# A change to a kernel

A Trainium2 kernel in raw Bass. Each change is traced through the code before it is run; then its result is given, and at the end why.

## The inputs

From the reference program:

~~~python
kernel_name = 'mk_xattn_seq_d2_seqx_r8_27a5d9'
~~~

The reference program's inputs, by name, type and shape:

~~~text
x: float32 [32, 64, 512]
ctx_4096: float32 [32, 64, 512]
mask_Bx1x4096_ff1: float32 [32, 1, 512]
L0_xattn_Wq: float32 [512, 512]
L0_xattn_Aq: float32 [512, 16]
L0_xattn_Bq: float32 [16, 512]
L0_xattn_Wk: float32 [512, 128]
L0_xattn_Ak: float32 [512, 16]
L0_xattn_Bk: float32 [16, 128]
L0_xattn_Wv: float32 [512, 128]
L0_xattn_Av: float32 [512, 16]
L0_xattn_Bv: float32 [16, 128]
L0_xattn_Wo: float32 [512, 512]
L0_xattn_Ao: float32 [512, 16]
L0_xattn_Bo: float32 [16, 512]
L1_xattn_W_in: float32 [192, 64]
L1_xattn_b_in: float32 [192]
L1_xattn_W_out: float32 [64, 64]
L1_xattn_b_out: float32 [64]
~~~

## The kernel

This version passes the check below. Parts that the changes do not touch are left out, as marked.

~~~python
from contextlib import ExitStack
import concourse.bass as bass
from concourse import mybir
F32 = mybir.dt.float32
F32R = mybir.dt.float32r
BF16 = mybir.dt.bfloat16
ACT = mybir.ActivationFunctionType
ALU = mybir.AluOpType
AX_X = mybir.AxisListType.X
N, S, H = 32, 64, 512
PAIRS = N // 2
P = 128
KT = H // P
NKV, REP, HD = 8, 4, 16
R = 16
CH, NC, NH1, HD1 = 64, 8, 8, 8
QD = 32
SCALE0 = HD ** -0.5
SCALE1 = HD1 ** -0.5
LORA = 2.0
EPS = 1e-5
PARTS = 3
MROWS = 32 * PARTS
UNITS1, UNITS0 = NC, 4
UNITS = UNITS1 + UNITS0
RING = 4
LOWS = 16
LOW = LOWS * P + 2 * P + 2 * H
CONSTS = 24 + QD + 2 * S
SROWS = 3 * QD
def low_factors(t, n):
    a = t[:, n * P:(n + 1) * P]
    right = LOWS * P
    if n < 2 * KT:
        return a, t[:, right + (n % 2) * P:right + (n % 2 + 1) * P], P
    right += 2 * P + (0 if n < 3 * KT else H)
    return a, t[:, right:right + H], H
def build(nc, xT, xn, cT, cn, mask, wq, wkv, wo, low, w1, consts, folds, fold1, ones1, b1v, w1bias, out):
    with ExitStack() as ctx:
        def sb(name, shape, dt=F32):
            return ctx.enter_context(nc.sbuf_tensor(name, shape, dt))
        def ps(name, dt=F32):
            return ctx.enter_context(nc.psum_tensor(name, [P, H], dt))
        def sem(name):
            return ctx.enter_context(nc.semaphore(name))
        masked_dram = nc.dram_tensor("masked_rows", (PAIRS, 2 * NC, 2, 2 * CH), BF16, kind="Internal").ap()
        k0_dram = nc.dram_tensor("k0_parts", (2, P, 2 * S), F32, kind="Internal").ap()
        q0_dram = nc.dram_tensor("q0_parts", (2, P, REP * 2 * S), F32, kind="Internal").ap()
        wq_sb = sb("wq_sb", [P, KT, REP, P])
        wkv_sb = sb("wkv_sb", [P, KT, 2, P])
        wo_sb = sb("wo_sb", [P, REP, H])
        woh = sb("woh", [P, REP, H], F32R)
        wol = sb("wol", [P, REP, H], F32R)
        low_sb = sb("low_sb", [P, LOW])
        w1_sb = sb("w1_sb", [P, 3, P])
        consts_sb = sb("consts_sb", [P, CONSTS])
        b1v_sb = sb("b1v_sb", [S, 1])
        w1bias_sb = sb("w1bias_sb", [S, P])
        b1_sb = consts_sb[:, 0:4]
        sel0_sb = consts_sb[:, 4:12]
        selq_sb = consts_sb[:, 12:16]
        selk_sb = consts_sb[:, 16:20]
        selh_sb = consts_sb[:, 20:22]
        selg_sb = consts_sb[0:SROWS, 22:24]
        ones0_sb = consts_sb[:, 24:24 + QD]
        selr_sb = consts_sb[:, 22:24]
        w1o_sb = [consts_sb[:, 24 + QD + k * S:24 + QD + (k + 1) * S] for k in range(2)]
        folds_sb = sb("folds_sb", [P, 18, P], BF16)
        fold0_sb = folds_sb[0:MROWS, 0:16, :].rearrange("p (b r m) n -> p b r m n", b=2, r=2)
        negc_sb = folds_sb[:, 16, :]
        ident_sb = folds_sb[:, 17, :]
        fold1_sb = sb("fold1_sb", [P, 2, NC, 2, 2, CH], BF16)
        mask_sb = sb("mask_sb", [N, H])
        masked_sb = sb("masked_sb", [N, 2, NC, 2, CH], BF16)
        xT_sb = sb("xT_sb", [P, KT, P])
        cT_sb = sb("cT_sb", [P, KT, P])
        xn_sb = sb("xn_sb", [P, H])
        cn_sb = sb("cn_sb", [P, H])
        mk_sb = sb("mk_sb", [P, H])
        q0h = sb("q0h", [P, 2, REP, S], F32R)
        q0l = sb("q0l", [P, 2, REP, S], F32R)
        k0h = sb("k0h", [P, 2, S], F32R)
        k0l = sb("k0l", [P, 2, S], F32R)
        kb0h = sb("kb0h", [P, 2, NKV, S], F32R)
        qs0 = sb("qs0", [SROWS, 4, 2, REP * S], F32R)
        ks0 = sb("ks0", [SROWS, 4, 2, S])
        kx0 = sb("kx0", [SROWS, 4, 2, 2, S], F32R)
        v0b = sb("v0b", [P, 2, 4, QD])
        m0 = sb("m0", [P, 32])
        m0p = sb("m0p", [P, PARTS, 32], BF16)
        m0r = sb("m0r", [P, 2, 32])
        mT0 = sb("mT0", [MROWS, P], BF16)
        w0 = sb("w0", [P, 2, REP * S])
        rec0 = sb("rec0", [P, 2, REP * S])
        o0 = sb("o0", [P, REP, 2, S])
        o0h = sb("o0h", [P, REP, 2, S], F32R)
        o0l = sb("o0l", [P, REP, 2, S], F32R)
        q1h = sb("q1h", [P, H], F32R)
        q1l = sb("q1l", [P, H], F32R)
        k1h = sb("k1h", [P, H], F32R)
        k1l = sb("k1l", [P, H], F32R)
        qm1h = sb("qm1h", [P, NC, 4, CH], F32R)
        kb1h = sb("kb1h", [P, NC, 4, CH], F32R)
        qs1 = sb("qs1", [P, 2, H])
        ks1 = sb("ks1", [P, 2, H])
        qx1 = sb("qx1", [P, NC, 2, 4, CH], F32R)
        kx1 = sb("kx1", [P, NC, 4, CH], F32R)
        v1b = sb("v1b", [P, NC, 2, 4, QD])
        m1 = sb("m1", [P, 2, 32])
        m1p = sb("m1p", [P, 2, PARTS, 32], BF16)
        m1r = sb("m1r", [P, 2, 2, 32])
        mT1 = sb("mT1", [P, 2, P], BF16)
        odd1 = sb("odd1", [P, 2, 2, 2, CH])
        sum1 = sb("sum1", [P, 2, 4 * CH])
        rec1 = sb("rec1", [P, 2, 4 * CH])
        o1n = sb("o1n", [P, 2, 2, 2, 2, CH])
        pT = sb("pT", [P, RING, H])
        y1 = sb("y1", [P, H])
        y = sb("y", [P, H])
        z = sb("z", [P, H])
        stats = sb("stats", [P, 6])
        mv = sb("mv", [P, 2])
        vare = sb("vare", [P, 1])
        minus_half = sb("minus_half", [P, 1])
        rstd = sb("rstd", [P, 1])
        res = sb("res", [P, H])
        SN = [ps("sn0"), ps("sn1")]
        ST = [ps("st0"), ps("st1")]
        PR = [ps("pr0"), ps("pr1")]
        PV = [ps("pv0"), ps("pv1")]
        ld_first = sem("ld_first")
        ld_wkv = sem("ld_wkv")
        ld_wq = sem("ld_wq")
        ld_wo = sem("ld_wo")
        ld_mask = sem("ld_mask")
        ld_fold = sem("ld_fold")
# ... lines 137 to 139 left out
        ld_c = sem("ld_c")
        ld_cn = sem("ld_cn")
        ld_xn = sem("ld_xn")
        ld_mk = sem("ld_mk")
# ... lines 144 to 153 left out
        set_bias = sem("set_bias")
        set_wo = sem("set_wo")
        set_pool = sem("set_pool")
        set_clear = sem("set_clear")
        set_low = sem("set_low")
        pe_kv0 = sem("pe_kv0")
        pe_q0 = sem("pe_q0")
        pe_sn = sem("pe_sn")
        pe_qk1 = sem("pe_qk1")
        pe_v1 = sem("pe_v1")
        pe_mt = sem("pe_mt")
        pe_st = sem("pe_st")
        pe_pv = sem("pe_pv")
        pe_o1 = sem("pe_o1")
        pe_o0 = sem("pe_o0")
        ac_q0h = sem("ac_q0h")
        ac_k0h = sem("ac_k0h")
        ac_v0 = sem("ac_v0")
        ac_qk1h = sem("ac_qk1h")
        ac_mt = sem("ac_mt")
        ac_ex = sem("ac_ex")
        ac_v1 = sem("ac_v1")
        ac_m1 = sem("ac_m1")
        ac_odd1 = sem("ac_odd1")
        ac_w0 = sem("ac_w0")
        ac_o0h = sem("ac_o0h")
        dv_q0l = sem("dv_q0l")
        dv_k0l = sem("dv_k0l")
        dv_mx = sem("dv_mx")
        dv_p1 = sem("dv_p1")
        dv_p0 = sem("dv_p0")
        dv_qk1l = sem("dv_qk1l")
        dv_s1 = sem("dv_s1")
        dv_r1 = sem("dv_r1")
        dv_n1 = sem("dv_n1")
        dv_r0 = sem("dv_r0")
        dv_n0 = sem("dv_n0")
# ... lines 191 to 201 left out
        BANK_MM = dict(start=True, stop=True)
        block = ctx.enter_context(nc.Block())
        def after(eng, signal, count):
            if not isinstance(count, int) or count > 0:
                eng.wait_ge(signal, count)
        @block.sync
        def _(sp):
            def load_x(j):
                sp.dma_start(xT_sb[:], xT[bass.ds(j * P, P)]).then_inc(ld_x, 16)
            def load_c(j):
                sp.dma_start(cT_sb[:], cT[bass.ds(j * P, P)]).then_inc(ld_c, 16)
            def load_cn(j):
                sp.dma_start(cn_sb[:], cn[bass.ds(j * P, P), :]).then_inc(ld_cn, 16)
            def load_rows(j):
                sp.dma_start(xn_sb[:], xn[bass.ds(j * P, P), :]).then_inc(ld_xn, 16)
                for n in range(2):
                    sp.dma_start(mk_sb[n * S:(n + 1) * S, :],
                                 mask[bass.ds(j * 2 + n, 1), :].to_broadcast([S, H])).then_inc(ld_mk, 16)
            def part_out(dram, m, part, ready, j, stored):
                sp.wait_ge(ready, j + 1)
                sp.dma_start(dram[m], part).then_inc(stored, 16)
            def stack(dst, dram, order, stored, j, done):
                sp.wait_ge(stored, j * 32 + 32)
                for k, m in enumerate(order):
                    sp.dma_start(dst[k * QD:(k + 1) * QD],
                                 dram[m].rearrange("(a p) n -> p a n", a=4)).then_inc(done, 16)
            def spread_qk1(j):
                after(sp, po_m1, j * 8)
                for m, (own, other, dst) in enumerate(((q1h, q1l, qs1), (k1l, k1h, ks1))):
                    sp.wait_ge(ac_qk1h, j * 2 + m + 1)
                    sp.wait_ge(dv_qk1l, j * 2 + m + 1)
                    for n in range(2):
                        rows, moved = slice(n * S, (n + 1) * S), slice((1 - n) * S, (2 - n) * S)
                        sp.dma_start(dst[rows, n, :], own[rows, :].bitcast(F32)).then_inc(ld_qk1, 16)
                        sp.dma_start(dst[moved, n, :], other[rows, :].bitcast(F32)).then_inc(ld_qk1, 16)
            def load_masked(j):
                sp.dma_start(fold1_sb[MROWS:MROWS + PARTS].rearrange("p a c n h t -> p (a c n h t)"),
                             masked_dram[bass.ds(j, 1)].rearrange("o a n k -> o (a n k)")
                             .to_broadcast([PARTS, 4 * NC * 2 * CH])).then_inc(ld_km, 16)
            load_cn(0)
            sp.dma_start(w1_sb[:], w1).then_inc(ld_first, 16)
            sp.dma_start(consts_sb[:], consts).then_inc(ld_first, 16)
            sp.wait_ge(set_pool, 1)
# ... lines 245 to 259 left out
            for hp in range(2):
                for g in range(2):
                    sp.dma_start(fold1_sb[:, hp, g * 4:(g + 1) * 4].rearrange("p c n h t -> p (c n h t)"),
                                 fold1[:, hp]).then_inc(ld_fold, 16)
            sp.dma_start(folds_sb[:], folds).then_inc(ld_fold, 16)
            for g in range(2):
# ... lines 266 to 274 left out
            load_rows(0)
            def step(i, more, more_cn):
                if more:
                    sp.wait_ge(pe_kv0, i + 1)
                    load_c(i + 1)
# ... lines 280 to 286 left out
                part_out(q0_dram, 1, q0l[:].bitcast(F32).rearrange("p b r q -> p (b r q)"), dv_q0l, i, st_q0)
                if more:
                    sp.wait_ge(pe_q0, i + 1)
                    load_x(i + 1)
                stack(qs0[:].bitcast(F32).rearrange("p a b m -> p a (b m)"), q0_dram, (0, 1, 0), st_q0, i, ld_q0)
                if more:
                    spread_qk1(i + 1)
                after(sp, dv_out, i)
                if not isinstance(i, int) or i > 0:
                    sp.dma_start(out[bass.ds((i - 1) * P, P), :], res[:]).then_inc(st_out, 16)
                    load_rows(i)
                if more:
                    sp.wait_ge(pe_st, i * UNITS + UNITS1)
                    load_masked(i + 1)
                if more_cn:
                    sp.wait_ge(pe_v1, i + 2)
                    load_cn(i + 2)
            step(0, True, True)
            with sp.Fori(1, PAIRS - 2) as i:
                step(i, True, True)
            step(PAIRS - 2, True, False)
            step(PAIRS - 1, False, False)
            sp.wait_ge(dv_out, PAIRS)
            sp.dma_start(out[(PAIRS - 1) * P:PAIRS * P, :], res[:]).then_inc(st_out, 16)
            sp.wait_ge(st_out, 16 * PAIRS)
        @block.tensor
        def _(pe):
            mm = nc.tensor.matmul
            def project_q1(j):
                pe.wait_ge(ld_cn, j * 16 + 16)
                mm(PR[0][:], w1_sb[:, 0], cn_sb[:], **BANK_MM).then_inc(pe_qk1, 1)
            def project_k1():
                mm(PR[1][:], w1_sb[:, 1], cn_sb[:], **BANK_MM).then_inc(pe_qk1, 1)
            def project_v1(j, a, b):
                if a == 0:
                    after(pe, ac_ex, j * UNITS - 1)
                for c in range(a, b):
                    last = mm(ST[0][:, c * P:(c + 1) * P], cn_sb[:, c * P:(c + 1) * P], w1_sb[:, 2, :], **BANK_MM)
                if b == NC // 2:
                    last.then_inc(pe_v1, 1)
            pe.wait_ge(ld_first, 16 * 2)
            project_q1(0)
            project_k1()
            project_v1(0, 0, NC // 2)
            def low_product(n, bank):
                a, b, w = low_factors(low_sb, n)
                mm(bank[:, 0:w], a, b, **BANK_MM).then_inc(set_bias, 1)
            pe.wait_ge(set_low, 16)
            for n in range(3 * KT):
                if n >= 2:
                    pe.wait_ge(set_w, n - 1)
                low_product(n, SN[n % 2])
            pe.wait_ge(set_w, 3 * KT - 1)
            pe.wait_ge(ld_bias, 16 * 2)
            mm(SN[0][:, 0:1], w1bias_sb[:], b1v_sb[:], **BANK_MM).then_inc(set_bias, 1)
            pe.wait_ge(set_w, 2 * KT)
            pe.wait_ge(ld_fold, 16 * 7)
            def step(i, first, more):
                def maxima1(c):
                    if c == 0:
                        after(pe, dv_n0, i * 2 - 1)
                    elif c == 1:
                        after(pe, ac_w0, i)
                    else:
                        pe.wait_ge(dv_mx, i * UNITS + c - 1)
                    for hp in range(2):
                        o = SN[c % 2][:, hp * 256:(hp + 1) * 256]
                        mm(o, qm1h[:, c, 2 * hp:2 * hp + 2, :].rearrange("p h q -> p (h q)"),
                           kb1h[:, c].rearrange("p a t -> p (a t)"), start=(hp == 0), stop=False)
                    for hp in range(2):
                        last = mm(SN[c % 2][:, hp * 256:(hp + 1) * 256], negc_sb,
                                  fold1_sb[:, 0, c].rearrange("p n h t -> p (n h t)"), start=False, stop=(hp == 1))
                    last.then_inc(pe_sn, 1)
                def maxima0(u):
                    b, rp = u // 2, u % 2
                    pe.wait_ge(dv_mx, i * UNITS + UNITS1 + u - 1)
                    mm(SN[u % 2][:], q0h[:, b, 2 * rp:2 * rp + 2, :].rearrange("p r q -> p (r q)"),
                       kb0h[:, b].rearrange("p g t -> p (g t)"), **BANK_MM).then_inc(pe_sn, 1)
                def project_q0(r):
                    for k in range(KT):
                        last = mm(PV[1][:, r * P:(r + 1) * P], wq_sb[:, k, r, :], xT_sb[:, k, :],
                                  start=(k == 0), stop=(k == KT - 1))
                    if r == REP - 1:
                        last.then_inc(pe_q0, 1)
                pe.wait_ge(ld_c, i * 16 + 16)
                after(pe, dv_n1, i * 4 - 2)
                for k in range(KT):
                    mm(PV[0][:, 0:P], wkv_sb[:, k, 0, :], cT_sb[:, k, :], start=(k == 0), stop=(k == KT - 1))
                for k in range(KT):
                    last = mm(PV[0][:, P:2 * P], cT_sb[:, k, :], wkv_sb[:, k, 1, :], start=(k == 0),
                              stop=(k == KT - 1))
                last.then_inc(pe_kv0, 1)
                if first:
                    pe.wait_ge(set_w, 3 * KT + 1)
                pe.wait_ge(ac_m1, i * 16 + 8)
                pe.wait_ge(ld_km, i * 16 + 16)
                maxima1(0)
                if not first:
                    outputs1(i - 1)
                else:
                    pe.wait_ge(dv_qk1l, 2)
                    for n in range(2):
                        low_product(3 * KT + n, PR[n])
                maxima1(1)
                pe.wait_ge(ld_x, i * 16 + 16)
                after(pe, dv_n1, i * 4)
                project_q0(0)
                maxima1(2)
                project_q0(1)
                maxima1(3)
                project_q0(2)
                pe.wait_ge(ac_m1, i * 16 + 16)
                maxima1(4)
                if first:
                    for n in range(2, 4):
                        pe.wait_ge(set_w, 3 * KT + n)
                        low_product(3 * KT + n, PR[n % 2])
                maxima1(5)
                project_q0(3)
                maxima1(6)
                maxima1(7)
                if first:
                    pe.wait_ge(set_w, LOWS + 1)
                if more:
                    after(pe, dv_y, i)
                    project_q1(i + 1)
                if not first:
                    outputs0(i - 1, 0)
                pe.wait_ge(po_kb0, i * 2 + 1)
                pe.wait_ge(ac_q0h, i + 1)
                maxima0(0)
                maxima0(1)
                pe.wait_ge(dv_p1, i * 5 + 5)
                mt = ST[1][:].bitcast(BF16)
                for g in range(2):
                    nc.tensor.transpose(mt[0:MROWS, g * P:(g + 1) * P], m1p[:, g].rearrange("p a m -> p (a m)"),
                                        ident_sb).then_inc(pe_mt, 1)
                if not first:
                    outputs0(i - 1, 1)
                def scores1(c):
                    if c == 0:
                        pe.wait_ge(po_m1, i * 8 + 4)
                        pe.wait_ge(ac_mt, i * 3 + 2)
                        pe.wait_ge(ac_v1, i * 4 + 4)
# ... lines 431 to 434 left out
                    for n in range(2):
                        o = ST[c % 2][:, n * 256:(n + 1) * 256]
                        kh = kb1h[:, c, 2 * n:2 * n + 2, :].rearrange("p h t -> p (h t)")
                        kx = kx1[:, c, 2 * n:2 * n + 2, :].rearrange("p h t -> p (h t)")
                        mm(o, kh, qm1h[:, c].rearrange("p h q -> p (h q)"), start=(n == 0), stop=False)
                        mm(o, kx, qx1[:, c, n].rearrange("p h q -> p (h q)"), start=False, stop=False)
                    for n in range(2):
                        o = ST[c % 2][:, n * 256:(n + 1) * 256]
                        for hp in range(2):
                            last = mm(o[:, hp * P:(hp + 1) * P],
                                      fold1_sb[:, hp, c, n].rearrange("p h t -> p (h t)"),
                                      mT1[:, c // 4, :], start=False, stop=(n == 1 and hp == 1))
                    last.then_inc(pe_st, 1)
                def values1(c):
                    if c == 0:
                        pe.wait_ge(ac_v0, i * 4 + 4)
                        pe.wait_ge(dv_k0l, i + 1)
                        pe.wait_ge(dv_q0l, i + 1)
                    pe.wait_ge(ac_ex, i * UNITS + c + 1)
                    for n in range(2):
                        for h in range(4):
                            last = mm(PV[c // 4][h * QD:(h + 1) * QD,
                                                 (n * 4 + c % 4) * CH:(n * 4 + c % 4 + 1) * CH],
                                      v1b[:, c, n, h, :],
                                      pT[:, c % RING, (n * 4 + h) * CH:(n * 4 + h + 1) * CH], **BANK_MM)
                    last.then_inc(pe_pv, 1)
                for c in range(NC):
                    scores1(c)
                    if c < 2:
                        maxima0(2 + c)
                    if c == 0 and more:
                        after(pe, dv_z, i)
                        project_k1()
                    if c >= 1:
                        values1(c - 1)
                    if c == 4:
                        pe.wait_ge(dv_p0, i * 5 + 5)
                        nc.tensor.transpose(SN[0][:].bitcast(BF16)[0:MROWS, 0:P],
                                            m0p[:].rearrange("p a m -> p (a m)"), ident_sb).then_inc(pe_mt, 1)
                def scores0(u):
                    if u == 0:
                        pe.wait_ge(ac_mt, i * 3 + 3)
                        pe.wait_ge(po_kb0, i * 2 + 2)
                        pe.wait_ge(ld_q0, i * 48 + 48)
                    pe.wait_ge(ac_ex, i * UNITS + UNITS1 + u - 1)
                    b = u // 2
                    for j in range(2):
                        pair = 2 * (u % 2) + j
                        o = ST[u % 2][:, j * 256:(j + 1) * 256]
                        mm(o, kx0[:, pair, b].rearrange("p g t -> p (g t)"), qs0[:, pair, b], start=(j == 0),
                           stop=False)
                    for j in range(2):
                        pair = 2 * (u % 2) + j
                        o = ST[u % 2][:, j * 256:(j + 1) * 256]
                        for rp in range(2):
                            last = mm(o[:, rp * P:(rp + 1) * P], fold0_sb[:, b, rp, pair, :], mT0[:],
                                      start=False, stop=(j == 1 and rp == 1))
                    last.then_inc(pe_st, 1)
                def values0(u):
                    pe.wait_ge(ac_ex, i * UNITS + UNITS1 + u + 1)
                    b = u // 2
                    for j in range(2):
                        pair = 2 * (u % 2) + j
                        rows = slice(pair * QD, (pair + 1) * QD)
                        pt = pT[:, u % RING, j * 256:(j + 1) * 256]
                        mm(SN[b][rows, 0:256], v0b[:, b, pair, :], pt, **BANK_MM)
                        last = mm(SN[b][rows, 256:512], ones0_sb, pt, **BANK_MM)
                    last.then_inc(pe_pv, 1)
                scores0(0)
                values1(NC - 1)
                for u in range(1, UNITS0):
                    scores0(u)
                    values0(u - 1)
                if more:
                    project_v1(i + 1, 0, NC // 4)
                values0(UNITS0 - 1)
                if more:
                    project_v1(i + 1, NC // 4, NC // 2)
            def outputs1(j):
                pe.wait_ge(dv_n1, j * 4 + 4)
                if not isinstance(j, int) or j < PAIRS - 1:
                    pe.wait_ge(ac_qk1h, j * 2 + 4)
                    pe.wait_ge(dv_qk1l, j * 2 + 4)
                for n in range(2):
                    for odd in range(2):
                        last = mm(PR[0][n * S:(n + 1) * S].rearrange("p (g c o q) -> p o g c q", g=2, c=2, q=CH)[:, odd],
                                  w1o_sb[odd], o1n[:, :, odd, n], **BANK_MM)
                last.then_inc(pe_o1, 1)
            def outputs0(j, half):
                if half == 0:
                    pe.wait_ge(ac_o0h, j + 1)
                    pe.wait_ge(po_o0l, j + 1)
                for r in (2 * half, 2 * half + 1):
                    oh = o0h[:, r].rearrange("p b q -> p (b q)")
                    ol = o0l[:, r].rearrange("p b q -> p (b q)")
                    mm(PR[1][:], oh, woh[:, r, :], start=(r == 0), stop=False)
                    mm(PR[1][:], oh, wol[:, r, :], start=False, stop=False)
                    last = mm(PR[1][:], ol, woh[:, r, :], start=False, stop=(r == REP - 1))
                if half == 1:
                    last.then_inc(pe_o0, 1)
            step(0, True, True)
            pe.wait_ge(set_wo, 2)
            with pe.Fori(1, PAIRS - 1) as i:
                step(i, False, True)
            step(PAIRS - 1, False, False)
            outputs1(PAIRS - 1)
            pe.wait_ge(dv_n0, 2 * PAIRS)
            for k in range(REP):
                last = mm(PR[1][:], o0[:, k].rearrange("p b q -> p (b q)"), wo_sb[:, k, :], start=(k == 0),
                          stop=(k == REP - 1))
            last.then_inc(pe_o0, 1)
        @block.scalar
        def _(act):
            f = nc.scalar.activation
            def high_q1(j):
                after(act, ac_m1, j * 16)
                after(act, ld_qk1, j * 128)
                act.wait_ge(pe_qk1, j * 2 + 1)
                f(q1h[:], PR[0][:], ACT.Identity, bias=b1_sb[:, 0:1]).then_inc(ac_qk1h, 1)
            def high_k1(j):
                act.wait_ge(pe_qk1, j * 2 + 2)
                f(k1h[:], PR[1][:], ACT.Identity, bias=b1_sb[:, 1:2]).then_inc(ac_qk1h, 1)
            def mask_high1(j, group, a, b):
                chunks = slice(group * 4, group * 4 + 4)
                for m in range(a, b):
                    src, dst, sel = ((q1h, qm1h, selq_sb), (k1h, kb1h, selk_sb))[m // 4]
                    act.wait_ge(ac_qk1h, j * 2 + 2)
                    f(dst[:, chunks, m % 4, :],
                      src[:].bitcast(F32).rearrange("p (c q) -> p c q", c=NC)[:, chunks], ACT.Copy,
                      scale=sel[:, m % 4:m % 4 + 1]).then_inc(ac_m1, 1)
            def copy_v1(j):
                act.wait_ge(pe_v1, j + 1)
                for dup in range(2):
                    for odd in range(2):
                        f(v1b[dup * CH:(dup + 1) * CH, odd::2, :, :, (2 * odd + dup) * HD1:(2 * odd + dup + 1) * HD1]
                          .rearrange("p c n h d -> p c (n h) d"),
                          ST[0][odd * CH:(odd + 1) * CH].rearrange("p (c s m d) -> p c s m d", c=NC // 2, s=2,
                                                                   d=HD1)[:, :, dup], ACT.Copy).then_inc(ac_v1, 1)
            def high_o0(j):
                act.wait_ge(dv_n0, j * 2 + 2)
                f(o0h[:].rearrange("p r b q -> p (r b q)"), o0[:].rearrange("p r b q -> p (r b q)"),
                  ACT.Copy).then_inc(ac_o0h, 1)
            act.wait_ge(ld_first, 16 * 2)
            high_q1(0)
            high_k1(0)
            mask_high1(0, 0, 0, 8)
            mask_high1(0, 1, 0, 8)
            act.wait_ge(ld_v1b, 16)
            copy_v1(0)
            def step(i, first, more):
                act.wait_ge(pe_kv0, i + 1)
                after(act, ld_k0, i * 48)
                f(k0h[:].rearrange("p b t -> p (b t)"), PV[0][:, 0:P], ACT.Copy).then_inc(ac_k0h, 1)
                if first:
                    act.wait_ge(set_pool, 2)
                for dup in range(2):
                    for b in range(2):
                        f(v0b[dup * S:(dup + 1) * S, b, :, dup * HD:(dup + 1) * HD],
                          PV[0][b * S:(b + 1) * S, P + dup * S:P + (dup + 1) * S]
                          .rearrange("p (m d) -> p m d", m=4), ACT.Copy).then_inc(ac_v0, 1)
                if not first:
                    high_o0(i - 1)
                act.wait_ge(pe_q0, i + 1)
                after(act, ld_q0, i * 48)
                f(q0h[:].rearrange("p b r q -> p r b q"),
                  PV[1][:].rearrange("p (r b q) -> p r b q", r=REP, b=2), ACT.Copy).then_inc(ac_q0h, 1)
                if more:
                    high_q1(i + 1)
                mt = ST[1][:].bitcast(BF16)
                act.wait_ge(pe_mt, i * 3 + 2)
                for g in range(2):
                    f(mT1[0:MROWS, g, :], mt[0:MROWS, g * P:(g + 1) * P], ACT.Copy).then_inc(ac_mt, 1)
                def exps(u):
                    act.wait_ge(pe_st, i * UNITS + u + 1)
                    if u < RING:
                        after(act, pe_pv, i * UNITS)
                    else:
                        act.wait_ge(pe_pv, i * UNITS + u - RING + 1)
                    f(pT[:, u % RING, :], ST[u % 2][:], ACT.Exp,
                      scale=SCALE1 if u < UNITS1 else SCALE0).then_inc(ac_ex, 1)
                def odd_sums(k):
                    act.wait_ge(pe_pv, i * UNITS + 4 * k + 4)
                    after(act, dv_s1, i * 4 - 2 * (1 - k))
                    f(odd1[:, k], PV[k][:].rearrange("p (n c o q) -> p o n c q", n=2, o=2, q=CH)[:, 1], ACT.Copy,
                      scale=selr_sb[:, 0:1]).then_inc(ac_odd1, 1)
                for u in range(UNITS1):
                    exps(u)
                    if u == 4:
                        odd_sums(0)
                    if more and u == 0:
                        high_k1(i + 1)
                    if more and u >= 3:
                        a, b = ((0, 1), (1, 2), (2, 3), (3, 4), (4, 5))[u - 3]
                        mask_high1(i + 1, 0, a, b)
                    if u == 4:
                        act.wait_ge(pe_mt, i * 3 + 3)
                        f(mT0[:], SN[0][:].bitcast(BF16)[0:MROWS, 0:P], ACT.Copy).then_inc(ac_mt, 1)
                for u in range(UNITS0):
                    exps(UNITS1 + u)
                    if u == 0:
                        odd_sums(1)
                    elif more and u < UNITS0 - 1:
                        mask_high1(i + 1, 0, u + 4, u + 5)
                act.wait_ge(pe_pv, i * UNITS + UNITS)
                after(act, dv_n0, i * 2)
                f(w0[:].rearrange("p s m -> p (s m)"), SN[1][:], ACT.Copy).then_inc(ac_w0, 1)
                if more:
                    mask_high1(i + 1, 0, 7, 8)
                    copy_v1(i + 1)
# ... lines 644 to 650 left out
        def _(pool):
            g = nc.gpsimd
            g.memset(low_sb[:, 0:LOW // 2], 0.0).then_inc(set_pool, 1)
            g.memset(v0b[:], 0.0).then_inc(set_pool, 1)
            g.memset(minus_half[:], -0.5).then_inc(set_pool, 1)
            def set_out(dst, src, sel, blocks, width, done):
                shape = [src.shape[0], blocks, sel.shape[1], width]
                g.tensor_tensor(dst, src.unsqueeze(2).to_broadcast(shape),
                                sel.unsqueeze(1).unsqueeze(3).to_broadcast(shape), ALU.mult).then_inc(done, 1)
            def set_low1(j, group):
                chunks = slice(group * 4, group * 4 + 4)
                pool.wait_ge(ld_qk1, j * 128 + 128)
                for n in range(2):
                    set_out(qx1[:, chunks, n], qs1[:, n].rearrange("p (c q) -> p c q", c=NC)[:, chunks], selq_sb,
                            4, CH, po_m1)
                for n in range(2):
                    set_out(kx1[:, chunks, 2 * n:2 * n + 2],
                            ks1[:, n].rearrange("p (c t) -> p c t", c=NC)[:, chunks], selh_sb, 4, CH, po_m1)
            pool.wait_ge(ld_first, 16 * 2)
            pool.wait_ge(set_pool, 3)
            def low_o0(j):
                pool.wait_ge(ac_o0h, j + 1)
                g.tensor_tensor(o0l[:], o0[:], o0h[:].bitcast(F32), ALU.subtract).then_inc(po_o0l, 1)
            def residual(j):
                pool.wait_ge(ld_xn, j * 16 + 16)
                pool.wait_ge(dv_y, j + 1)
                g.tensor_tensor(y[:], y1[:], xn_sb[:], ALU.add).then_inc(po_y, 1)
            def deviation(j):
                pool.wait_ge(dv_st, j * 2 + 2)
                g.tensor_tensor(rstd[:], vare[:], minus_half[:], ALU.pow).then_inc(po_rstd, 1)
            def step(i, first, more):
                if not first:
                    low_o0(i - 1)
                pool.wait_ge(ac_k0h, i + 1)
                set_out(kb0h[:], k0h[:].bitcast(F32), sel0_sb, 2, S, po_kb0)
                if first:
                    set_low1(0, 0)
                    set_low1(0, 1)
                if not first:
                    residual(i - 1)
                pool.wait_ge(ld_k0, i * 48 + 48)
                set_out(kx0[:].rearrange("p a b g t -> p (a b) g t"), ks0[:].rearrange("p a b t -> p (a b) t"),
                        selg_sb, 8, S, po_kb0)
                if not first:
                    deviation(i - 1)
                if more:
                    for group in range(2):
                        pool.wait_ge(pe_st, i * UNITS + 4 * group + 4)
                        set_low1(i + 1, group)
            step(0, True, True)
            with pool.Fori(1, PAIRS - 1) as i:
                step(i, False, True)
            step(PAIRS - 1, False, False)
            residual(PAIRS - 1)
            deviation(PAIRS - 1)
        @block.vector
        def _(dve):
            v = nc.vector
            v.memset(low_sb[:, LOW // 2:], 0.0).then_inc(set_clear, 1)
            dve.wait_ge(ld_mask, 16 * 2)
            for hp in range(2):
                v.tensor_scalar(masked_sb[:, hp], mask_sb[:].rearrange("p (c t) -> p c t", c=NC).unsqueeze(2)
                                .to_broadcast([N, NC, 2, CH]), 0.0, None, ALU.is_le).then_inc(set_mask, 1)
            def low_qk1(j):
                after(dve, ld_qk1, j * 128)
                for m, (hi, lo) in enumerate(((q1h, q1l), (k1h, k1l))):
                    dve.wait_ge(ac_qk1h, j * 2 + m + 1)
                    v.scalar_tensor_tensor(out=lo[:], in0=PR[m][:], scalar=b1_sb[:, m:m + 1],
                                           in1=hi[:].bitcast(F32), op0=ALU.add,
                                           op1=ALU.subtract).then_inc(dv_qk1l, 1)
            dve.wait_ge(ld_first, 16 * 2)
            low_qk1(0)
            def whole(w, n, bank, loaded):
                dve.wait_ge(loaded, 16)
                dve.wait_ge(set_bias, n + 1 if n < 3 * KT else n + 2)
                v.scalar_tensor_tensor(out=w, in0=bank[:, 0:w.shape[1]], scalar=LORA, in1=w, op0=ALU.mult,
                                       op1=ALU.add).then_inc(set_w, 1)
            for n in range(2 * KT):
                whole(wkv_sb[:, n // 2, n % 2, :], n, SN[n % 2], ld_wkv)
            for n in range(2 * KT, 3 * KT):
                whole(wq_sb[:, n - 2 * KT].rearrange("p r m -> p (r m)"), n, SN[n % 2], ld_wq)
            dve.wait_ge(set_bias, 3 * KT + 1)
            v.tensor_tensor(b1_sb[:, 3:4], SN[0][:, 0:1], b1_sb[:, 2:3], ALU.add).then_inc(set_w, 1)
            def whole_out(r):
                whole(wo_sb[:, r, :], 3 * KT + r, PR[r % 2], ld_wo)
            def split_out():
                flat = "p r n -> p (r n)"
                dve.wait_ge(set_w, LOWS + 1)
                v.tensor_copy(woh[:].rearrange(flat), wo_sb[:].rearrange(flat)).then_inc(set_wo, 1)
                dve.wait_ge(set_wo, 1)
                v.tensor_tensor(wol[:].rearrange(flat), wo_sb[:].rearrange(flat),
                                woh[:].bitcast(F32).rearrange(flat), ALU.subtract).then_inc(set_wo, 1)
            def alone():
                dve.wait_ge(ld_mask, 16)
            def split3(m, p, r, done, at):
                v.tensor_copy(p[0], m).then_inc(done, 1)
                dve.wait_ge(done, at + 1)
                v.tensor_tensor(r[0], m, p[0], ALU.subtract).then_inc(done, 1)
                dve.wait_ge(done, at + 2)
                v.tensor_copy(p[1], r[0]).then_inc(done, 1)
                dve.wait_ge(done, at + 3)
                v.tensor_tensor(r[1], r[0], p[1], ALU.subtract).then_inc(done, 1)
                dve.wait_ge(done, at + 4)
                v.tensor_copy(p[2], r[1]).then_inc(done, 1)
            def reciprocal0(j, half):
                dve.wait_ge(ac_w0, j + 1)
                cols = slice(half * P, (half + 1) * P)
                v.reciprocal(rec0[:, 1, cols], w0[:, 1, cols]).then_inc(dv_r0, 1)
            def normalise0(j, b, values):
                dve.wait_ge(dv_r0, j * 3 + (3 if b else 1))
                v.tensor_tensor(o0[:, :, b, :], values.rearrange("p (r q) -> p r q", r=REP),
                                rec0[:, b].rearrange("p (r q) -> p r q", r=REP), ALU.mult).then_inc(dv_n0, 1)
            def masked_y(j):
                dve.wait_ge(pe_o1, j + 1)
                dve.wait_ge(ld_mk, j * 32 + 32)
                v.scalar_tensor_tensor(out=y1[:], in0=PR[0][:], scalar=b1_sb[:, 3:4], in1=mk_sb[:], op0=ALU.add,
                                       op1=ALU.mult).then_inc(dv_y, 1)
            def sum_z(j):
                dve.wait_ge(po_y, j + 1)
                dve.wait_ge(pe_o0, j + 1)
                v.tensor_tensor(z[:], PR[1][:], y[:], ALU.add).then_inc(dv_z, 1)
            def statistics(j):
                dve.wait_ge(dv_z, j + 1)
                v.bn_stats(stats[:], z[:]).then_inc(dv_bn, 1)
                alone()
                dve.wait_ge(dv_bn, j + 1)
                v.bn_aggr(mv[:], stats[:]).then_inc(dv_st, 1)
                dve.wait_ge(dv_st, j * 2 + 1)
                v.tensor_scalar(vare[:], mv[:, 1:2], EPS, None, ALU.add).then_inc(dv_st, 1)
            def normalise(j):
                dve.wait_ge(po_rstd, j + 1)
                after(dve, st_out, j * 16)
                v.tensor_scalar(res[:], z[:], mv[:, 0:1], rstd[:, 0:1], ALU.subtract,
                                ALU.mult).then_inc(dv_out, 1)
            def step(i, first, more):
                for u in range(UNITS1):
                    if u < 2 and not first:
                        reciprocal0(i - 1, u)
                    dve.wait_ge(pe_sn, i * UNITS + u + 1)
                    v.tensor_reduce(m1[:, u // 4, (u % 4) * 8:(u % 4) * 8 + 8],
                                    SN[u % 2][:].rearrange("p (m t) -> p m t", t=CH), AX_X,
                                    ALU.max).then_inc(dv_mx, 1)
                    if u in (1, 2, 4, 5) and first:
                        whole_out({1: 0, 2: 1, 4: 2, 5: 3}[u])
                    if u == 1 and not first:
                        normalise0(i - 1, 1, w0[:, 0])
                    if u == 5 and not first:
                        masked_y(i - 1)
                    if u == 3:
                        dve.wait_ge(ac_v0, i * 4 + 4)
                        after(dve, ld_k0, i * 48)
                        v.tensor_tensor(k0l[:].rearrange("p b t -> p (b t)"), PV[0][:, 0:P],
                                        k0h[:].bitcast(F32).rearrange("p b t -> p (b t)"),
                                        ALU.subtract).then_inc(dv_k0l, 1)
                dve.wait_ge(dv_mx, i * UNITS + UNITS1)
                split3(m1[:], [m1p[:, :, k, :] for k in range(PARTS)], [m1r[:, k] for k in range(2)], dv_p1,
                       i * 5)
                for u in range(UNITS0):
                    dve.wait_ge(pe_sn, i * UNITS + UNITS1 + u + 1)
                    v.tensor_reduce(m0[:, u * NKV:(u + 1) * NKV],
                                    SN[u % 2][:].rearrange("p (m t) -> p m t", t=S), AX_X,
                                    ALU.max).then_inc(dv_mx, 1)
                    if u == 1 and not first:
                        sum_z(i - 1)
                    if u == 1:
                        dve.wait_ge(ac_q0h, i + 1)
                        after(dve, ld_q0, i * 48)
                        v.tensor_tensor(q0l[:].rearrange("p b r q -> p r b q"),
                                        PV[1][:].rearrange("p (r b q) -> p r b q", r=REP, b=2),
                                        q0h[:].bitcast(F32).rearrange("p b r q -> p r b q"),
                                        ALU.subtract).then_inc(dv_q0l, 1)
                    if u == 2 and more:
                        low_qk1(i + 1)
                dve.wait_ge(dv_mx, i * UNITS + UNITS)
                split3(m0[:], [m0p[:, k, :] for k in range(PARTS)], [m0r[:, k] for k in range(2)], dv_p0,
                       i * 5)
                if first:
                    split_out()
                else:
                    statistics(i - 1)
                for k in range(2):
                    even, odd = (PV[k][:].rearrange("p (n c o q) -> p o n c q", n=2, o=2, q=CH)[:, o] for o in range(2))
                    dve.wait_ge(ac_odd1, i * 2 + k + 1)
                    v.scalar_tensor_tensor(out=sum1[:, k].rearrange("p (n c q) -> p n c q", n=2, q=CH), in0=even,
                                           scalar=selr_sb[:, 1:2], in1=odd1[:, k], op0=ALU.mult,
                                           op1=ALU.add).then_inc(dv_s1, 1)
# ... lines 837 to 842 left out
                    for o, part in enumerate((even, odd)):
                        v.scalar_tensor_tensor(out=o1n[:, k, o], in0=part, scalar=selr_sb[:, o:o + 1],
                                               in1=sum1[:, k].rearrange("p (n c q) -> p n c q", n=2, q=CH),
                                               op0=ALU.mult, op1=ALU.mult).then_inc(dv_n1, 1)
                    if k == 0 and not first:
# ... lines 848 to 862 left out
def lay_out(inp):
    import numpy as np
    def bf16(a):
        return (np.asarray(a, np.float32).view(np.uint32) >> 16).astype(np.uint16)
    x, c = np.asarray(inp["x"]), np.asarray(inp["ctx_4096"])
    def turned(a):
        return np.ascontiguousarray(a.reshape(PAIRS, P, KT, P).transpose(0, 3, 2, 1)).reshape(PAIRS * P, KT, P)
    def by_r(a, axis):
        s = a.shape
        a = a.reshape(s[:axis] + (NKV, REP, HD) + s[axis + 1:])
        return np.swapaxes(a, axis, axis + 1).reshape(s)
    def by_half(a):
        return a.reshape(-1, 4, 2, HD).transpose(0, 2, 1, 3).reshape(-1, P)
# ... lines 876 to 887 left out
    C = 64
# ... lines 889 to 904 left out
    biases = [np.tile(b, 2).reshape(P, 1) for b in (bin_[0:C], bin_[C:2 * C], bout, np.zeros(C, np.float32))]
# ... lines 906 to 922 left out
        for hp in range(2):
# ... lines 924 to 943 left out
def kernel(**inputs):
    import concourse.bacc as _bacc
    from concourse.bass_utils import run_bass_kernel_spmd as _run
    nc = _bacc.Bacc("TRN2", target_bir_lowering=False, num_devices=1)
    arrays = lay_out(inputs)
    args = {k: nc.dram_tensor(f"in_{k}", a.shape, mybir.dt.from_np(a.dtype), kind="ExternalInput").ap()
            for k, a in arrays.items()}
    out = nc.dram_tensor("out", (N * S, H), F32, kind="ExternalOutput").ap()
    build(nc, out=out, **args)
    r = _run(nc, [{f"in_{k}": a for k, a in arrays.items()}], core_ids=[0])
    return r.results[0]["out"].reshape(N, S, H)
~~~

## The check

Each version is built for the chip and then run in the instruction-level simulator with its race detector on. The run must end, and the outputs must be finite and agree with the reference within bounds. A version can fail by a data race, a semaphore race, a deadlock, NaN or inf, wrong values, a read of memory that it has not written, or a refusal by the build. The simulator fills memory that was never written with NaN and refuses most reads of bytes that still belong to an earlier tile.

## Change 1, to the kernel above

~~~diff
--- before.py
+++ after.py
@@ -52,6 +52,8 @@
         woh = sb("woh", [P, REP, H], F32R)
         wol = sb("wol", [P, REP, H], F32R)
         low_sb = sb("low_sb", [P, LOW])
+        w1h = sb("w1h", [P, 2, P], F32R)
+        w1l = sb("w1l", [P, 2, P], F32R)
         w1_sb = sb("w1_sb", [P, 3, P])
         consts_sb = sb("consts_sb", [P, CONSTS])
         b1v_sb = sb("b1v_sb", [S, 1])
@@ -70,8 +72,6 @@
         negc_sb = folds_sb[:, 16, :]
         ident_sb = folds_sb[:, 17, :]
         fold1_sb = sb("fold1_sb", [P, 2, NC, 2, 2, CH], BF16)
-        mask_sb = sb("mask_sb", [N, H])
-        masked_sb = sb("masked_sb", [N, 2, NC, 2, CH], BF16)
         xT_sb = sb("xT_sb", [P, KT, P])
         cT_sb = sb("cT_sb", [P, KT, P])
         xn_sb = sb("xn_sb", [P, H])
@@ -95,6 +95,8 @@
         o0 = sb("o0", [P, REP, 2, S])
         o0h = sb("o0h", [P, REP, 2, S], F32R)
         o0l = sb("o0l", [P, REP, 2, S], F32R)
+        cnh = sb("cnh", [P, H], F32R)
+        cnl = sb("cnl", [P, H], F32R)
         q1h = sb("q1h", [P, H], F32R)
         q1l = sb("q1l", [P, H], F32R)
         k1h = sb("k1h", [P, H], F32R)
@@ -115,6 +117,9 @@
         rec1 = sb("rec1", [P, 2, 4 * CH])
         o1n = sb("o1n", [P, 2, 2, 2, 2, CH])
         pT = sb("pT", [P, RING, H])
+        mask_sb = pT[0:N, 0, :]
+        masked_sb = pT[0:N, 1:3, :].rearrange("p a b -> p (a b)").bitcast(BF16).rearrange(
+            "p (a c h t) -> p a c h t", a=2, c=NC, h=2)
         y1 = sb("y1", [P, H])
         y = sb("y", [P, H])
         z = sb("z", [P, H])
@@ -169,6 +174,9 @@
         ac_q0h = sem("ac_q0h")
         ac_k0h = sem("ac_k0h")
         ac_v0 = sem("ac_v0")
+        set_w1 = sem("set_w1")
+        ac_cnh = sem("ac_cnh")
+        dv_cnl = sem("dv_cnl")
         ac_qk1h = sem("ac_qk1h")
         ac_mt = sem("ac_mt")
         ac_ex = sem("ac_ex")
@@ -312,11 +320,10 @@
         @block.tensor
         def _(pe):
             mm = nc.tensor.matmul
-            def project_q1(j):
-                pe.wait_ge(ld_cn, j * 16 + 16)
-                mm(PR[0][:], w1_sb[:, 0], cn_sb[:], **BANK_MM).then_inc(pe_qk1, 1)
-            def project_k1():
-                mm(PR[1][:], w1_sb[:, 1], cn_sb[:], **BANK_MM).then_inc(pe_qk1, 1)
+            def project_qk1(m):
+                mm(PR[m][:], w1h[:, m], cnh[:], start=True, stop=False)
+                mm(PR[m][:], w1l[:, m], cnh[:], start=False, stop=False)
+                mm(PR[m][:], w1h[:, m], cnl[:], start=False, stop=True).then_inc(pe_qk1, 1)
             def project_v1(j, a, b):
                 if a == 0:
                     after(pe, ac_ex, j * UNITS - 1)
@@ -325,8 +332,9 @@
                 if b == NC // 2:
                     last.then_inc(pe_v1, 1)
             pe.wait_ge(ld_first, 16 * 2)
-            project_q1(0)
-            project_k1()
+            pe.wait_ge(ld_cn, 16)
+            for m in range(2):
+                mm(PR[m][:], w1_sb[:, m], cn_sb[:], **BANK_MM).then_inc(pe_qk1, 1)
             project_v1(0, 0, NC // 2)
             def low_product(n, bank):
                 a, b, w = low_factors(low_sb, n)
@@ -409,7 +417,11 @@
                     pe.wait_ge(set_w, LOWS + 1)
                 if more:
                     after(pe, dv_y, i)
-                    project_q1(i + 1)
+                    if first:
+                        pe.wait_ge(set_w1, 2)
+                    pe.wait_ge(ac_cnh, i + 1)
+                    pe.wait_ge(dv_cnl, i + 1)
+                    project_qk1(0)
                 if not first:
                     outputs0(i - 1, 0)
                 pe.wait_ge(po_kb0, i * 2 + 1)
@@ -464,7 +476,7 @@
                         maxima0(2 + c)
                     if c == 0 and more:
                         after(pe, dv_z, i)
-                        project_k1()
+                        project_qk1(1)
                     if c >= 1:
                         values1(c - 1)
                     if c == 4:
@@ -577,6 +589,7 @@
             act.wait_ge(ld_first, 16 * 2)
             high_q1(0)
             high_k1(0)
+            f(w1h[:], w1_sb[:, 0:2], ACT.Copy).then_inc(set_w1, 1)
             mask_high1(0, 0, 0, 8)
             mask_high1(0, 1, 0, 8)
             act.wait_ge(ld_v1b, 16)
@@ -592,6 +605,9 @@
                         f(v0b[dup * S:(dup + 1) * S, b, :, dup * HD:(dup + 1) * HD],
                           PV[0][b * S:(b + 1) * S, P + dup * S:P + (dup + 1) * S]
                           .rearrange("p (m d) -> p m d", m=4), ACT.Copy).then_inc(ac_v0, 1)
+                if more:
+                    act.wait_ge(ld_cn, i * 16 + 32)
+                    f(cnh[:], cn_sb[:], ACT.Copy).then_inc(ac_cnh, 1)
                 if not first:
                     high_o0(i - 1)
                 act.wait_ge(pe_q0, i + 1)
@@ -709,7 +725,7 @@
             v.memset(low_sb[:, LOW // 2:], 0.0).then_inc(set_clear, 1)
             dve.wait_ge(ld_mask, 16 * 2)
             for hp in range(2):
-                v.tensor_scalar(masked_sb[:, hp], mask_sb[:].rearrange("p (c t) -> p c t", c=NC).unsqueeze(2)
+                v.tensor_scalar(masked_sb[:, hp], mask_sb.rearrange("p (c t) -> p c t", c=NC).unsqueeze(2)
                                 .to_broadcast([N, NC, 2, CH]), 0.0, None, ALU.is_le).then_inc(set_mask, 1)
             def low_qk1(j):
                 after(dve, ld_qk1, j * 128)
@@ -720,6 +736,8 @@
                                            op1=ALU.subtract).then_inc(dv_qk1l, 1)
             dve.wait_ge(ld_first, 16 * 2)
             low_qk1(0)
+            dve.wait_ge(set_w1, 1)
+            v.tensor_tensor(w1l[:], w1_sb[:, 0:2], w1h[:].bitcast(F32), ALU.subtract).then_inc(set_w1, 1)
             def whole(w, n, bank, loaded):
                 dve.wait_ge(loaded, 16)
                 dve.wait_ge(set_bias, n + 1 if n < 3 * KT else n + 2)
@@ -796,6 +814,9 @@
                         normalise0(i - 1, 1, w0[:, 0])
                     if u == 5 and not first:
                         masked_y(i - 1)
+                    if u == 2 and more:
+                        dve.wait_ge(ac_cnh, i + 1)
+                        v.tensor_tensor(cnl[:], cn_sb[:], cnh[:].bitcast(F32), ALU.subtract).then_inc(dv_cnl, 1)
                     if u == 3:
                         dve.wait_ge(ac_v0, i * 4 + 4)
                         after(dve, ld_k0, i * 48)
~~~

### Trace

**Step 1. The hunks in order.**
- `w1h`, `w1l` are added: [P,2,P] F32R, 1 KiB per partition each.
- The tensors `mask_sb` (2 KiB) and `masked_sb` (2·8·2·64 bf16 = 4 KiB) are removed.
- `cnh`, `cnl` are added: [P,512] F32R, 2 KiB each.
- `mask_sb` becomes pT slot 0, partitions 0..31. `masked_sb` becomes slots 1 and 2 viewed as bf16.
- Semaphores `set_w1`, `ac_cnh`, `dv_cnl` are added.
- `project_q1`/`project_k1` become `project_qk1(m)`: three F32R matmuls into PR[m].
- The PE prologue waits on `ld_cn` and runs the two old fp32 matmuls for pair 0.
- In the PE step, the wait on `ld_cn` becomes waits on `set_w1`, `ac_cnh`, `dv_cnl`; `project_qk1(1)` replaces `project_k1()`.
- Act writes `w1h` in its prologue and `cnh` in each step but the last.
- DVE changes one mask spelling, writes `w1l` in its prologue and `cnl` at u == 2.

**Step 2. Space and views.** Added: 1024+1024+2048+2048 = 6144 bytes. Removed: 2048+4096 = 6144. Net zero. The bf16 view has 2·512·2 = 2048 elements per partition, and 2·8·2·64 = 2048, so the rearrange fits. `pT` is declared ahead of both views, and the block bodies come later. The DMA lines that fill `mask_sb` and store `masked_sb` are left out; they are unchanged and meet access patterns instead of tensors, with the same shapes.

**Step 3. Does an exp overwrite the mask bytes too early?** The first pT write is `f(pT[:, 0, :], ...)` in step 0, after `pe_st` ≥ 1. PE reaches `scores1(0)` only after `pe.wait_ge(ld_km, i * 16 + 16)`, so after `load_masked(0)` landed. That load reads pair 0 of `masked_dram`, which is stored from `masked_sb`, which DVE writes after reading `mask_sb`. `mask_sb` is therefore dead by then. For the stores, the wait ahead of `load_masked(0)` is in the left-out lines. The load covers all 2·NC blocks of pair 0, so every store that writes any of them must have landed for it to be ordered at all. A store split by pair would be another case, but nothing printed suggests it. Both `masked_sb` halves lie in slots 1 and 2, apart from slot 0, so DVE's read and write do not overlap. No other printed line touches pT earlier.

**Step 4. w1h and w1l.** Act has waited `ld_first` 32 and writes `w1h`, making `set_w1` 1. DVE has waited `ld_first` too, then waits `set_w1` 1, subtracts and makes it 2. The second increment is ordered behind the first, so wait 1 has a single cause. PE in step 0 waits `set_w1` 2 before `project_qk1(0)`; later trips are covered by that wait on the same queue. For progress, act reaches `w1h` after `high_k1(0)`, which needs `pe_qk1` 2 from the PE prologue. DVE's `low_qk1(0)` ahead of its wait needs only act's two high writes. No cycle.

**Step 5. cnh read after write, by hand.** i = 0: act waits `ld_cn` 32, so pair 1 in `cn_sb`. `load_cn(1)` is in left-out lines; the old `project_q1(1)` in step 0 waited the same 32, and the printed step 0 issues only `load_cn(2)`. Could it be issued too late for the earlier wait? The left-out region before `load_rows(0)` is the sync prologue, where maxima1(0) also needs its loads; the seven left-out lines inside `step` fit the K0/Q0 stores, and a pair-0-only load does not fit that repeated function. The exact line remains unseen.

i = 7: act waits 144, nine loads, so `load_cn(8)`, issued at the end of sync step 6 after `pe_v1` ≥ 8. `project_v1(7)` in PE step 6 gives that count. Sync step 6 also needs `dv_out` 6 and `pe_st` 80, both made in step 6 by work that does not need act's step 7. i = 14: act waits 256, sixteen loads; `load_cn(15)` comes from sync step 13, the last loop trip. i = 15 has `more` False. Counts agree.

**Step 6. Reuse of cn_sb.** `load_cn(i+2)` waits `pe_v1` ≥ i+2, which ends `project_v1(i+1)`. On the PE queue that follows the waits on `ac_cnh` i+1 and `dv_cnl` i+1, so act's and DVE's reads have completed. The removed PE wait on `ld_cn` also protected `project_v1`; it is replaced through act's wait and `ac_cnh`. In the prologue `pe.wait_ge(ld_cn, 16)` stays.

**Step 7. Reuse of cnh and cnl.** Their last readers in trip i−1 are PE's `project_qk1(1)` in the scores loop and DVE's `cnl` subtraction. Act in trip i waits `pe_kv0` i+1, incremented by a later matmul. The Trainium skill, on the tensor engine, says matmuls start and complete in program order, so the old reads are over; the DVE read is covered because PE waited `dv_cnl` i. DVE's `cnl` write at u == 2 follows `pe_sn` 12i+3, again a later matmul. Nothing is overwritten live.

**Step 8. Can the new DVE wait lock?** At u == 2 DVE waits `ac_cnh` i+1. Act gets there after `pe_kv0` i+1, `ld_k0` 48i and four v0b copies. `ld_k0` 48i belongs to the previous trip. PE issues the K/V group before `maxima1(0)`, so `pe_kv0` does not need this DVE trip beyond what is already past. In step 0 `set_pool` 2 is a pool memset. In later trips `high_o0` now follows `cnh`; it needs `dv_n0` 2i, whose half 1 is made at u == 1, before DVE's new wait. PE waits `dv_cnl` after `maxima1(7)`, whereas DVE's u == 2 needs only `pe_sn` 12i+3. No cycle.

**Step 9. PSUM banks.** `project_qk1(0)` sits at the old place after `dv_y` i, so masked_y has left PR[0]; in step 0 `set_w` LOWS+1 has emptied PR. `project_qk1(1)` comes after `outputs0(i-1, 1)` and `dv_z` i, so the PR[1] group has closed and been read. The first matmul has start=True and the other two cover the same [P,512], so the sums accumulate properly. `pe_qk1` gains 1 per projection, 2 per pair: readers' 2j+1 and 2j+2 hold.

**Step 10. Operands and values.** All matmul operands of `project_qk1` are F32R, written as F32R by act or DVE, as with q0h/k0l. DVE's subtractions read SBUF from partition 0 on both inputs. w·c becomes wh·ch + wl·ch + wh·cl; only wl·cl is dropped, a product of two rounding remainders. Pair 0 keeps plain fp32. The bias is still added in `high_q1` and `low_qk1`, so no term is lost or doubled.

**Step 11. Weighing.** No fault follows from the printed lines. The riskiest new access is pT under the mask buffers, closed by `pe.wait_ge(ld_km, i * 16 + 16)` ahead of any exp, with the unseen store wait as remaining doubt. Second is the earlier `ld_cn` 32 wait of act, which rests on the unseen place of `load_cn(1)`. The forecast is a pass.

Verdict before the run: it passes the check (chance of passing: 85 in 100).

### Result

The version passed the check.

## Why change 1 passed

A near version deadlocked:

~~~text
DeadlockException: Deadlock detected!
simulate(): machine quiescent with 18 timeline(s) still parked — deadlock:
  core 0 I-111: parked on SemWait { wait: SyncWait { sync_type: semaphore, id: 152, ant_name: Some("dv_q0l"), wait_mode: sem_ge_imm, wait_value: Some(1), wait_reg: None }, receive_overhead_ns: 0 }
  core 0 I-1453: parked on SemWait { wait: SyncWait { sync_type: semaphore, id: 131, ant_name: Some("pe_qk1"), wait_mode: sem_ge_imm, wait_value: Some(3), wait_reg: None }, receive_overhead_ns: 8 }
[cut]
~~~

From that version to this one:

~~~diff
--- before.py
+++ after.py
@@ -737,4 +737,6 @@
             dve.wait_ge(ld_first, 16 * 2)
             low_qk1(0)
+            dve.wait_ge(set_w1, 1)
+            v.tensor_tensor(w1l[:], w1_sb[:, 0:2], w1h[:].bitcast(F32), ALU.subtract).then_inc(set_w1, 1)
             def whole(w, n, bank, loaded):
                 dve.wait_ge(loaded, 16)
~~~

The count of `set_w1` is the place where the near version breaks. PE in the first step waits `pe.wait_ge(set_w1, 2)` before `project_qk1(0)`, and only two instructions raise it: act's `f(w1h[:], w1_sb[:, 0:2], ACT.Copy)` and DVE's `v.tensor_tensor(w1l[:], ...)`. DVE's pair of lines keeps it right: it waits 1, writes `w1l`, and makes the count 2.

The near version lacks both lines. There `set_w1` stops at 1, so PE never leaves that wait and `project_qk1(0)` never issues. The message fits: I-1453 is parked on `pe_qk1` for 3, likely act's `high_q1(1)`, which waits `j * 2 + 1` = 3; the two prologue matmuls give only 2. I-111 is parked on `dv_q0l` for 1, likely the sync queue's `part_out` of `q0l`. DVE writes `q0l` after the second `m0` maximum, whose matmul `maxima0(1)` stands on the PE queue behind the stuck wait. The part of the message shown does not include PE's own wait.

The deciding rule comes from the code: a wait for 2 on a semaphore that each instruction raises by 1 needs two increments. The same lines also give `w1l` its only writer before PE reads it.

On a chip. No chip run of this version is shown, and a pass in the simulator leaves that open.

The trace in hindsight. The forecast was right. Step 4 decided it: it counts both increments of `set_w1`, orders them, and shows that act and DVE reach them without PE's step. Step 3 rested on left-out lines for the stores of `masked_sb`, and step 5 guessed that `load_cn(1)` is in the sync prologue. The pass settles in the simulator that act's wait for `ld_cn` 32 is met and that the mask bytes under `pT` raise no race or wrong value. It also settles the value question of step 10 within the check's bounds.

To carry over. When a change adds a setup semaphore that a consumer waits on with a fixed count, find every instruction that raises it, and check that each can be reached before that consumer's later work is needed.
